# A change to a kernel

A Trainium2 kernel in raw Bass. Each change is traced through the code before it is run; then its result is given, and at the end why.

## The inputs

From the reference program:

~~~python
kernel_name = 'mk_gnn_preln_d1_gnn_r16_673c24'
~~~

The reference program's inputs, by name, type and shape:

~~~text
x: float32 [1024, 512]
src: int32 [16384]
dst: int32 [16384]
L0_gnn_cond: float32 [16, 256, 512]
L0_gnn_bn_w: float32 [512]
L0_gnn_bn_b: float32 [512]
L0_gnn_gcn_in_w: float32 [512, 512]
L0_gnn_gcn_in_b: float32 [512]
L0_gnn_gcn_out_w: float32 [512, 512]
L0_gnn_gcn_out_b: float32 [512]
L0_gnn_Wq: float32 [4, 512, 512]
L0_gnn_Wk: float32 [4, 512, 512]
L0_gnn_Wv: float32 [4, 512, 512]
L0_gnn_Wo: float32 [4, 512, 512]
L0_gnn_ln2_w: float32 [4, 512]
L0_gnn_ln2_b: float32 [4, 512]
L0_gnn_ln3_w: float32 [4, 512]
L0_gnn_ln3_b: float32 [4, 512]
L0_gnn_geglu_w: float32 [4, 512, 4096]
L0_gnn_geglu_b: float32 [4, 4096]
L0_gnn_ffo_w: float32 [4, 2048, 512]
L0_gnn_ffo_b: float32 [4, 512]
~~~

## The kernel

This version passes the check below. Parts that the changes do not touch are left out, as marked.

~~~python
import concourse.bass as bass
from concourse import mybir
from contextlib import ExitStack
def gnn_preln_kernel(
    nc: bass.Bass,
    x: bass.AP,
    src: bass.AP,
    dst: bass.AP,
    condT: bass.AP,
    pieces: bass.AP,
    cols: bass.AP,
    rows: bass.AP,
    out: bass.AP,
):
    f32 = mybir.dt.float32
    f32r = mybir.dt.float32r
    f16 = mybir.dt.float16
# ... lines 18 to 22 left out
    P = 128
    N, D = x.shape
    NT, KC = N // P, D // P
# ... lines 26 to 28 left out
    E = src.shape[0] * src.shape[1]
    CHUNKS = E // P
    HALF = N // 2
# ... lines 32 to 35 left out
    FIRST_PIECES = 10
    COL = {"bn_w": 0, "bn_b": 4, "ln2_w": 8, "ln2_b": 24, "ln3_w": 40, "ln3_b": 56, "geglu_b": 72}
    EPS = 1e-5
    FLUSHES = 3
# ... lines 40 to 45 stand in the diff
    ROUND = 1.5 * 2.0 ** 23
# ... lines 47 to 52 stand in the diff
        def sb(name, shape, dt, where=ctx):
            return where.enter_context(nc.sbuf_tensor(name, shape, dt))
        def sem(name):
            return ctx.enter_context(nc.semaphore(name))
        stage = sb("stage", [P, 2, 1024], f32)
        oT_hi = sb("oT_hi", [P, PAIRS, P], f32r)
        oT_lo = sb("oT_lo", [P, PAIRS, P], f32r)
        o_full = sb("o_full", [P, PAIRS, P], f32)
        full = sb("full", [P, 2, D], f32)
# ... lines 62 to 69 left out
        nmx = sb("nmx", [P, 2], f32)
        rsum = sb("rsum", [P, 2], f32)
        rinv = sb("rinv", [P, 2], f32)
        deg = sb("deg", [P, NT], f32)
        dinv = sb("dinv", [P, NT], f32)
        bn = sb("bn", [P, 8], f32)
        x_stats = sb("x_stats", [P, NT, 6], f32)
        x_mv = sb("x_mv", [P, NT, 2], f32)
        x_veps = sb("x_veps", [P, NT], f32)
# ... lines 79 to 84 stand in the diff
        def overlay(*uses):
            made = []
            for use in uses:
                with ExitStack() as where:
                    made.append([sb(*one, where) for one in use])
            big = max(sum(size(one) for one in use) for use in uses)
            ctx.enter_context(nc.sbuf_tensor(f"room_of_{uses[0][0][0]}", [P, big], mybir.dt.int8))
            return made
        def size(one):
            n = 2 if one[2] in (f16, i16) else 4
            for d in one[1][1:]:
                n *= d
            return n
        (h,), (oh_s, oh_d, iota0, iota1, shift, minus, before, ones16, ind, ge, per_col, need_row), (_, raw0) = overlay(
            [("h", [P, NT, D], f32)],
            [("oh_s", [P, RING, P], f16), ("oh_d", [P, RING, HALF], f16), ("iota0", [P, SLOTS + 1], f16),
             ("iota1", [P, HALF], f16), ("shift", [P, HALF], f16), ("minus", [P, P], f16),
# ... lines 102 to 109 stand in the diff
            [("over_wq_lo", [P, KC, D], f32), ("dig_l", [P, NT, HALF], f32), ("xs_b", [P, NT // 2, D], f32)])
        (at_hi,), cond, xT3 = overlay(
            [("at_hi", [P, NT, N], f32r)],
            [(f"cond{s}_{part}", [P, KC, 2 * M], f32r) for s in range(2) for part in ("hi", "lo")],
            [(f"xT3{s}_{part}", [P, KC, HALF], f32r) for s in range(2) for part in ("hi", "lo")])
        cond_hi, cond_lo, xT3_hi, xT3_lo = cond[0::2], cond[1::2], xT3[0::2], xT3[1::2]
        (at_lo,), (counts,), (z1, x1), (v_hi, v_lo), (wg_hi, wg_lo) = overlay(
            [("at_lo", [P, NT, N], f32r)],
# ... lines 118 to 121 left out
        (x0T,), (oh_s2, oh_d2), (at16,), (xs_2,), (kT_hi, kT_lo, pT), (wf_hi, wf_lo) = overlay(
            [("x0T", [P, KC, N], f32)],
            [("oh_s2", [P, RING, P], f16), ("oh_d2", [P, RING, HALF], f16)],
            [("at16", [P, NT, N], i16)],
            [("xs_2", [P, NT, D], f32)],
            [("kT_hi", [P, 2 * M], f32r), ("kT_lo", [P, 2 * M], f32r),
             ("pT", [P, 4, 2, P], f32r)],
            [("wf_hi", [P, 2, 2, D], f32r), ("wf_lo", [P, 2, 2, D], f32r)])
        (d_low, d_high), (xs_hi,), (at16b,), (pe_, pn, q_sb, z2, xT2_hi, xT2_lo), (f0_hi, f0_lo) = overlay(
            [("d_low", [P, CHUNKS, 32], f16), ("d_high", [P, 32, CHUNKS], f16)],
            [("xs_hi", [P, NT, D], f32r)],
            [("at16b", [P, NT, N], i16)],
            [("p_exp", [P, 2, M], f32), ("p_norm", [P, 2, M], f32), ("q_sb", [P, D], f32),
             ("z2", [P, D], f32), ("xT2_hi", [P, KC, P], f32r), ("xT2_lo", [P, KC, P], f32r)],
            [("f0_hi", [P, 2, N], f32r), ("f0_lo", [P, 2, N], f32r)])
        (xs_lo,), (z3,), (f1_hi, f1_lo) = overlay(
# ... lines 138 to 147 stand in the diff
        yT_lo = w_lo[:, 1:3].rearrange("p a c n -> p (a c n)").rearrange("p (k n) -> p k n", n=N)
        f_hi, f_lo = [f0_hi, f1_hi], [f0_lo, f1_lo]
        pos_in = dig_h[:, 0:2, :].rearrange("p a (c n) -> p (a c) n", n=P)
        strip = ind[:, :, :].rearrange("p b n -> p (b n)")[:, 0:HALF + 3 * P]
        one_of = [ind[:, 3, :], ind[:, 7, :]]
        upto = dig_l[:, 0, :].bitcast(f16).rearrange("p (b n) -> p b n", n=P)
        d5_i = dig_l[:, 1, 0:2 * CHUNKS].bitcast(i32).rearrange("p (a n) -> p a n", a=2)
        blk_i = dig_l[:, 2, 0:CHUNKS].bitcast(i32)
# ... lines 156 to 175 left out
        def low_of(t):
            return dig_l[:, t, 0:HALF // 2].bitcast(i16)
        def low_sum(t):
            return counts[:, t, 0:HALF // 2].bitcast(i16)
        def digit(words):
            return words.bitcast(i16).rearrange("p (n two) -> p n two", two=2)[:, :, 0]
        def xs_of(use, t):
            return xs_2[:, t, :] if use else (xs_a, xs_b)[t // (NT // 2)][:, t % (NT // 2), :]
# ... lines 184 to 189 stand in the diff
        cols_in, ends_in, row_in = sem("cols_in"), sem("ends_in"), sem("row_in")
        stage_in = [sem("stage_in0"), sem("stage_in1")]
        raw_in = sem("raw_in")
        res_in = [sem("res_in0"), sem("res_in1")]
        at_out, at_in, out_done = sem("at_out"), sem("at_in"), sem("out_done")
        waited = sem("waited")
        const_ok, iota_ok, before_ok = sem("const_ok"), sem("iota_ok"), sem("before_ok")
        ends_ok, ind_ok, d5_ok, pay_ok = sem("ends_ok"), sem("ind_ok"), sem("d5_ok"), sem("pay_ok")
        col_mm, col_ok, upto_ok, n_mm, need_ok = (sem("col_mm"), sem("col_ok"), sem("upto_ok"), sem("n_mm"),
# ... lines 199 to 207 stand in the diff
        x0_ok, x0_far, res_ok, x0_mm, x0T_ok = sem("x0_ok"), sem("x0_far"), sem("res_ok"), sem("x0_mm"), sem("x0T_ok")
        bn_ok, bnf_ok, y_far, y_hi, y_lo = sem("bn_ok"), sem("y_far"), sem("bnf_ok"), sem("y_hi"), sem("y_lo")
        c_hi, c_lo = sem("c_hi"), sem("c_lo")
        oh_ok, sign_ok, oh_used, a_hi, a_lo = sem("oh_ok"), sem("sign_ok"), sem("oh_used"), sem("a_hi"), sem("a_lo")
        a_digit, a_low, a_dec = sem("a_digit"), sem("a_low"), sem("a_dec")
        xs_lo_odd, agg_half = sem("xs_lo_odd"), sem("agg_half")
        deg_mm, deg_ok, dinv_ok = sem("deg_mm"), sem("deg_ok"), sem("dinv_ok")
        g_mm, xs_ok, xs_hi_ok, xs_lo_ok, agg_mm, gcn_ok = (
            sem("g_mm"), sem("xs_ok"), sem("xs_hi_ok"), sem("xs_lo_ok"), sem("agg_mm"), sem("gcn_ok"))
        hT_mm = sem("hT_mm")
        w_hi_ok, w_ok = sem("w_hi_ok"), sem("w_ok")
# ... lines 219 to 254 left out
        def _(sp):
            sp.dma_start(ends_i[:, 0, :], src).then_inc(ends_in, 16)
            sp.dma_start(ends_i[:, 1, :], dst).then_inc(ends_in, 16)
            for half in range(2):
                r = slice(half * NT // 2, (half + 1) * NT // 2)
                sp.dma_start(x1[:, r, :], x.rearrange("(t p) d -> p t d", p=P)[:, r, :]).then_inc(x_in[half], 16)
            sp.dma_start(cols_sb[:, :], cols).then_inc(cols_in, 16)
            sp.dma_start(bias_row[:, :], rows[0:1, :].partition_broadcast(P)).then_inc(row_in, 16)
# ... lines 263 to 278 left out
            sp.dma_start(at_s, at16[:, :, :].rearrange("p t n -> p (t n)")).then_inc(at_out, 16)
            for n in range(8, FIRST_PIECES):
                piece(n, n % 2)
            sp.wait_ge(w_ok, FIRST_PIECES)
# ... lines 283 to 288 left out
            sp.dma_start(bias_row[:, :], rows[1:2, :].partition_broadcast(P)).then_inc(row_in, 16)
            with sp.Fori(0, L) as l:
# ... lines 291 to 294 left out
                with sp.Fori(0, MG // 2) as j:
                    for a in range(2):
                        for r in range(4):
                            n = FIRST_PIECES + PIECES * l + 8 * j + 4 * a + r
                            sp.wait_ge(w_ok, n - 1)
                            sp.dma_start(stage[:, r % 2, :], pieces[n]).then_inc(stage_in[r % 2], 16)
                sp.wait_ge(h_bias, GROUPS * l + GROUPS)
                sp.dma_start(bias_row[:, :], rows[bass.ds(2 + l, 1), :].partition_broadcast(P)).then_inc(row_in, 16)
                sp.wait_ge(w_ok, FIRST_PIECES + PIECES * l + PIECES)
# ... lines 304 to 308 left out
            sp.wait_ge(w_ok, FIRST_PIECES + PIECES * L)
            for half, buf in enumerate((xs_a, xs_b)):
                r = slice(half * NT // 2, (half + 1) * NT // 2)
                sp.dma_start(buf[:, :, :], x.rearrange("(t p) d -> p t d", p=P)[:, r, :])\
                  .then_inc(res_in[half], 16)
# ... lines 314 to 320 left out
        def _(pool):
            pool.sem_inc(f_ok, 2)
            pool.sem_inc(x3_ok, 2)
            pool.memset(ident[:, :], 0.0).then_inc(const_ok, 1)
            pool.memset(mhalf[:, :], -0.5).then_inc(const_ok, 1)
            pool.wait_ge(const_ok, 2)
            pool.affine_select(out=ident[:, :], in_=ident[:, :], compare_op=ALU.not_equal, fill=1.0, base=0,
                               pattern=[[-1, P]], channel_multiplier=1).then_inc(const_ok, 1)
            pool.memset(ones16[:, :], 1.0).then_inc(const_ok, 1)
            pool.iota(iota0[:, :], pattern=[[1, SLOTS + 1]], base=0, channel_multiplier=0,
                      allow_small_or_imprecise_dtypes=True).then_inc(iota_ok, 1)
            pool.iota(index[:, :], pattern=[[1, 1]], base=1, channel_multiplier=1,
# ... lines 333 to 340 stand in the diff
                pool.wait_ge(rs, 2 * k + 1)
                pool.tensor_tensor(rstd[:, :], veps[:, :], mhalf[:, 0:1], ALU.pow).then_inc(rs, 1)
            def w_low(n, slot, hi, lo):
                pool.wait_ge(w_hi_ok, n + 1)
                pool.tensor_tensor(lo, stage[:, slot, :], bits(hi), ALU.subtract).then_inc(w_ok, 1)
            pool.wait_ge(d5_ok, 1)
            pool.wait_ge(iota_ok, 1)
            pool.tensor_tensor(d_low[:, :, :], d5[:, 0, :].unsqueeze(2).broadcast_to([P, CHUNKS, 32]),
                               iota0[:, 0:32].unsqueeze(1).broadcast_to([P, CHUNKS, 32]),
                               ALU.subtract).then_inc(d_low_ok, 1)
            for half in range(2):
                part = slice(half * NT // 2, (half + 1) * NT // 2)
                pool.wait_ge(x_ln, NT * half + NT)
                pool.tensor_scalar(x_veps[:, part], x_mv[:, part, 1], EPS, None, ALU.add).then_inc(x_rs, 1)
                pool.wait_ge(x_rs, 4 * half + 1)
                pool.tensor_tensor(x_rstd[:, part], x_veps[:, part], mhalf[:, part], ALU.pow).then_inc(x_rs, 1)
                pool.wait_ge(x_rs, 4 * half + 2)
                pool.tensor_tensor(x_nm[:, part], x_mv[:, part, 0], x_rstd[:, part], ALU.mult).then_inc(x_rs, 1)
                pool.wait_ge(x_rs, 4 * half + 3)
                pool.tensor_scalar(x_nm[:, part], x_nm[:, part], -1.0, None, ALU.mult).then_inc(x_rs, 1)
                if half == 0:
                    w_low(0, 0, attn_place(0, 0, 0), attn_place(1, 0, 0))
            pool.wait_ge(b_ln, 2 * KC)
            pool.tensor_scalar(x_veps[:, 0:KC], x_mv[:, 0:KC, 1], EPS, None, ALU.add).then_inc(b_rs, 1)
            pool.wait_ge(b_rs, 1)
            pool.tensor_tensor(x_veps[:, KC:2 * KC], x_veps[:, 0:KC], mhalf[:, 0:KC], ALU.pow).then_inc(b_rs, 1)
            pool.wait_ge(deg_ok, 1)
            pool.tensor_tensor(dinv[:, :], deg[:, :], mhalf[:, :], ALU.pow).then_inc(dinv_ok, 1)
            def zero_q():
                pool.memset(bits(qbd_hi[:, :, :, :]), 0.0).then_inc(qb_zero, 1)
                pool.memset(bits(qbd_lo[:, :, :, :]), 0.0).then_inc(qb_zero, 1)
            def xs_split(use, step):
                for t in range(0, NT, step):
# ... lines 374 to 382 stand in the diff
                    pool.wait_ge(x2_hi_ok, GROUPS * l + g + 1)
                    pool.tensor_tensor(xT2_lo[:, :, :].rearrange("p k n -> p (k n)"), full[:, 0, :],
                                       bits(xT2_hi[:, :, :].rearrange("p k n -> p (k n)")),
                                       ALU.subtract).then_inc(x2_ok, 1)
                rsqrt(norm0 + 1)
                x2_low(1)
                with pool.Fori(1, GROUPS - 1) as g:
                    rsqrt(norm0 + 2 * g)
# ... lines 391 to 400 left out
                def f_low(j, a, s):
                    half, c = s // 2, s % 2
                    pool.wait_ge(f_hi_ok, 32 * l + 8 * j + 4 * a + s + 1)
                    pool.tensor_tensor(f_lo[a][:, c, half * HALF:(half + 1) * HALF], ff[:, s % 2, :],
                                       bits(f_hi[a][:, c, half * HALF:(half + 1) * HALF]),
                                       ALU.subtract).then_inc(f_ok, 1)
# ... lines 407 to 435 left out
            for t in range(NT):
                pool.wait_ge(y_hi, KC + t + 1)
                pool.tensor_tensor(yT_lo[:, :, t * P:(t + 1) * P],
                                   full[:, t % 2, :].rearrange("p (k n) -> p k n", n=P),
                                   bits(yT_hi[:, :, t * P:(t + 1) * P]), ALU.subtract).then_inc(y_lo, 1)
            xs_split(1, 2)
        @block.scalar
        def _(act):
            def w_high(n, slot, place):
                wait_apart(act, stage_in[slot], 8 * n + (16 if slot == 0 else 8))
                act.activation(place, stage[:, slot, :], ACT.Copy).then_inc(w_hi_ok, 1)
            def cond_high(n, slot, part, raw):
                act.activation(cond_hi[slot][:, 2 * part:2 * part + 2, :].rearrange("p k n -> p (k n)"), raw[:, part, :],
                               ACT.Copy).then_inc(c_hi, 1)
            act.wait_ge(col_mm, 1)
            act.activation(per_col[:, :], ps[:, 0, 0:NT], ACT.Copy).then_inc(col_ok, 1)
            act.activation(deg[:, :], ps[:, 0, 0:NT], ACT.Copy).then_inc(col_ok, 1)
            act.wait_ge(col_ok, 2)
            act.wait_ge(before_ok, 1)
# ... lines 455 to 458 left out
            act.activation(need[0:NT, :], ps[0:NT, 1, 0:1], ACT.Copy, scale=1.0 / P, bias=(P - 1) / 2 / P)\
                .then_inc(need_ok, 1)
            act.wait_ge(need_ok, 1)
            act.activation(need[0:NT, :], need[0:NT, :], ACT.Copy, bias=ROUND).then_inc(need_ok, 1)
            act.wait_ge(need_ok, 2)
            act.activation(need_row[0:NT, :], need[0:NT, 0:1].broadcast_to([NT, P]), ACT.Copy, bias=-ROUND)\
# ... lines 465 to 474 stand in the diff
                               bias=x_nm[:, t:t + 1]).then_inc(x0_ok, 1)
            def x0T_of(t):
                act.wait_ge(x0_mm, t + 1)
# ... lines 478 to 480 left out
            def y_high(k):
                act.wait_ge(bn_ok, 3)
                act.activation(yT_hi[:, k, :], x0T[:, k, :], ACT.Identity, scale=bn[:, k:k + 1],
                               bias=bn[:, KC + k:KC + k + 1]).then_inc(y_hi, 1)
            def y_by_scalar(k):
                act.activation(y_place(k), x0T[:, k, :], ACT.Identity, scale=bn[:, k:k + 1],
                               bias=bn[:, KC + k:KC + k + 1]).then_inc(y_far, 1)
            def xs_high(use, t):
                act.wait_ge(xs_ok, NT * use + t + 1)
                act.activation(xs_hi[:, t, :], xs_of(use, t), ACT.Copy).then_inc(xs_hi_ok, 1)
# ... lines 491 to 495 left out
            def sign(c):
                if c >= RING:
                    act.wait_ge(oh_used, c - RING + 1)
                act.activation(oh_d[:, c % RING, 0:SLOTS + 1], iota0[:, :], ACT.Sign, scale=-1.0,
                               bias=chunk[:, c:c + 1])\
                    .then_inc(sign_ok, 1)
            def signs(first, end):
                for c in range(first, end):
# ... lines 504 to 507 left out
                z1_of(t)
            act.wait_ge(iota_ok, 1)
            act.wait_ge(pos_ok, 4)
# ... lines 511 to 519 stand in the diff
                    y_by_scalar(k)
                y_high(k)
            for t in range(NT):
                first = G_FIRST + 1 + G_STEP * t
                signs(first, min(first + G_STEP, CHUNKS))
# ... lines 525 to 527 left out
            def a_digits(f):
                place = [counts[:, t, HALF:N] if f == 0 else dig_h[:, t, :] for t in range(NT)]
                def cut_at(t):
                    if f == 2:
                        act.wait_ge(a_acc, 2 * t + 2)
# ... lines 533 to 540 stand in the diff
                    if f == 2 and t in (3, 5):
                        high(t // 2 - 1)
                if f == 2:
                    for t in range(2, NT):
# ... lines 545 to 570 left out
            act.wait_ge(agg_half, 1)
# ... lines 572 to 575 left out
            act.wait_ge(agg_mm, NT)
            with act.Fori(0, L) as l:
                def raw_here(n):
                    wait_apart(act, raw_in, 16 * GROUPS * l + 16 * n + 16)
                def v_high(u, mc, slot, bank=V_BANK):
                    act.wait_ge(v_mm, u + 1)
                    act.activation(v_hi[:, slot, mc, :], ps[:, bank, :], ACT.Copy).then_inc(v_hi_ok, 1)
                def k_high(u):
                    act.wait_ge(k_mm, u + 1)
                    act.activation(kT_hi[:, :], ps[:, K_BANK, :], ACT.Copy).then_inc(k_hi_ok, 1)
# ... lines 586 to 589 left out
                def q_copy(g):
                    act.wait_ge(q_mm, g + 1)
                    act.activation(q_sb[:, :], ps[:, Y_BANK, :], ACT.Copy, scale=Q_SCALE).then_inc(q_ok, 1)
# ... lines 593 to 603 left out
                def x3_high(t):
                    act.wait_ge(t3_mm, NT * l + t + 1)
                    wait_apart(act, x3_ok, NT * l + t + 1)
                    for k in range(KC):
                        last = act.activation(full[:, t % 2, k * P:(k + 1) * P],
                                              ps[:, T3_BANK[t], k * P:(k + 1) * P], ACT.Identity,
                                              scale=cols_sb[:, bass.ds(COL["ln3_w"] + KC * l + k, 1)],
                                              bias=cols_sb[:, bass.ds(COL["ln3_b"] + KC * l + k, 1)])
# ... lines 612 to 618 left out
                def unit(u, g, p, par, last=False, first=False, opens_last=False):
# ... lines 620 to 623 left out
                    for b in range(2):
                        e = act.activation(pe_[:, b, :], ps[:, S_BANK, b * M:(b + 1) * M], ACT.Exp,
                                           bias=nmx[:, b:b + 1], accum_out=rsum[:, b:b + 1])
# ... lines 627 to 688 left out
                def gelu(j, a, s, weights=True):
                    b = COL["geglu_b"] + 32 * l + 16 + 4 * j + 2 * a + s % 2
                    wait_apart(act, u_mm, 32 * l + 8 * j + 4 * a + s + 1)
                    act.activation(gel[:, s % 2, :], ps[:, step_bank(j, a, s, 1), :], ACT.Gelu,
                                   bias=cols_sb[:, bass.ds(b, 1)]).then_inc(gel_ok, 1)
                    if weights:
                        w_high(FIRST_PIECES + PIECES * l + 8 * j + 4 * a + 2 + s, s % 2, mlp_place(0, j, a, s))
                def f_high(j, a, s):
                    half, c = s // 2, s % 2
# ... lines 698 to 722 left out
            act.wait_ge(w_ok, FIRST_PIECES + PIECES * L)
# ... lines 724 to 730 left out
            for t in range(NT):
                act.activation(at_hi[:, t, :], at16b[:, t, :], ACT.Copy, bias=FLUSHES * MID_LOW)\
                    .then_inc(a_hi, 1)
            act.wait_ge(a_lo, 2 * NT)
# ... lines 735 to 743 left out
        def _(dve):
# ... lines 745 to 754 left out
                dve.wait_ge(ln, 2 * k + 2)
                dve.wait_ge(rs, 2 * k + 2)
            def norm(k, parts):
                norm_stats(k, parts)
# ... lines 759 to 764 stand in the diff
            dve.tensor_scalar(d5_i[:, 0, :], ends_i[:, 1, :], 31, None, ALU.bitwise_and).then_inc(ends_ok, 1)
            dve.tensor_scalar(d5_i[:, 1, :], ends_i[:, 1, :], 5, None, ALU.logical_shift_right).then_inc(ends_ok, 1)
            dve.wait_ge(ends_ok, 1)
            for b in range(NT):
                last = dve.tensor_scalar(ind[:, b, :], blk_i, float(b), None, ALU.is_equal)
            last.then_inc(ind_ok, 1)
            dve.wait_ge(ends_ok, 4)
            dve.tensor_copy(d5[:, :, :], d5_i).then_inc(d5_ok, 1)
            dve.tensor_scalar(pay_half[:, :, 1], ends_i[:, 1, :], 1.0, -0.5, ALU.add, ALU.mult).then_inc(pay_ok, 1)
            dve.tensor_scalar(pay_half[:, :, 0], low_i[:, :], -0.5, None, ALU.mult).then_inc(pay_ok, 1)
            dve.tensor_scalar(lane_of, iota1[:, 0:P], P + 0.5, None, ALU.subtract).then_inc(pay_ok, 1)
            def x_stats_of(half):
                tiles = range(half * NT // 2, (half + 1) * NT // 2)
                dve.wait_ge(x_in[half], 16)
# ... lines 779 to 782 left out
                dve.wait_ge(x_ln, NT * half + NT // 2)
# ... lines 784 to 797 left out
            dve.tensor_reduce(pos, pos_in.rearrange("p b c -> p c b"), AX.X, ALU.add).then_inc(pos_ok, 1)
            dve.wait_ge(pos_ok, 2)
            dve.tensor_scalar(chunk_up, pos, 1.0 / P, ROUND, ALU.mult, ALU.add).then_inc(pos_ok, 1)
            dve.wait_ge(pos_ok, 3)
            dve.tensor_scalar(chunk[:, :], chunk_up, ROUND, 0.5, ALU.subtract, ALU.add).then_inc(pos_ok, 1)
            dve.wait_ge(pos_ok, 4)
            dve.scalar_tensor_tensor(lane[:, :], chunk[:, :], -float(P), pos, ALU.mult, ALU.add).then_inc(pos_ok, 1)
            def strips():
                dve.memset(strip[:, 0:3 * P], 0.0).then_inc(strip_ok, 1)
                dve.tensor_scalar(strip[:, 3 * P:], iota1[:, :], index[:, 0:1], None, ALU.is_equal).then_inc(strip_ok, 1)
# ... lines 808 to 813 left out
            def batch_stats(half):
                dve.wait_ge(x0T_ok, NT // 2 * (half + 1))
                for k in range(KC):
                    last = dve.bn_stats(x_stats[:, 2 * k + half, :], x0T[:, k, half * HALF:(half + 1) * HALF])
                last.then_inc(b_ln, KC // 2)
                if half:
                    dve.wait_ge(b_ln, KC)
                    for k in range(KC):
                        dve.bn_aggr(x_mv[:, k, :], x_stats[:, 2 * k:2 * k + 2, :].rearrange("p a s -> p (a s)"))\
                            .then_inc(b_ln, 1)
            def batch_scale():
                dve.wait_ge(b_rs, 2)
# ... lines 826 to 830 left out
                dve.tensor_tensor(sh, x_mv[:, 0:KC, 0], sc, ALU.mult).then_inc(bn_ok, 1)
                dve.wait_ge(bn_ok, 2)
                dve.tensor_tensor(sh, cols_sb[:, COL["bn_b"]:COL["bn_b"] + KC], sh, ALU.subtract).then_inc(bn_ok, 1)
            def scatter(c):
                if c >= RING:
                    dve.wait_ge(oh_used, c - RING + 1)
                dve.tensor_scalar(oh_d[:, c % RING, 2 * P:4 * P].bitcast(f32), lane_of, lane[:, c:c + 1],
                                  pay_word[:, c:c + 1], ALU.is_equal, ALU.mult).then_inc(oh_ok, 1)
# ... lines 839 to 844 left out
            def xs_low(t):
                dve.wait_ge(xs_hi_ok, t + 1)
                dve.tensor_tensor(xs_lo[:, t, :], xs_of(0, t), bits(xs_hi[:, t, :]), ALU.subtract).then_inc(xs_lo_ok, 1)
            def first_w_low(n):
                dve.wait_ge(w_hi_ok, n + 1)
                which = max(n - 2, 0) // 2
                dve.tensor_tensor(attn_place(1, which, n % 2), stage[:, n % 2, :], bits(attn_place(0, which, n % 2)),
                                  ALU.subtract).then_inc(w_ok, 1)
# ... lines 853 to 861 stand in the diff
                    .then_inc(bnf_ok, 1)
            def y_low(k):
                if k < 2:
                    dve.wait_ge(bnf_ok, k + 1)
                else:
                    dve.wait_ge(y_far, k - 1)
                dve.wait_ge(y_hi, k + 1)
                dve.tensor_tensor(yT_lo[:, k, :], y_place(k), bits(yT_hi[:, k, :]), ALU.subtract).then_inc(y_lo, 1)
            def scatters(first, end):
                for c in range(first, end):
                    scatter(c)
            x_stats_of(1)
            dve.wait_ge(pay_ok, 3)
            dve.wait_ge(pos_ok, 5)
            scatters(0, 8)
            for t in range(4, NT):
# ... lines 878 to 900 stand in the diff
                    dve.tensor_scalar(ge[0:NT, :], iota0[0:NT, 0:SLOTS], first_c[0:NT, 0:1], None, ALU.is_ge)\
                        .then_inc(ge_ok, 1)
                if c == 64:
                    dve.wait_ge(ge_mm, 1)
                    dve.tensor_scalar(bank_i[0:1, :], ps[0:1, 3, 0:SLOTS], float(HALF), -float(HALF),
                                      ALU.mult, ALU.add).then_inc(bank_ok, 1)
                if c in range(G_FIRST + G_STEP + 4, CHUNKS, G_STEP):
                    xs_low((c - G_FIRST - G_STEP - 4) // G_STEP)
# ... lines 909 to 914 left out
            dve.tensor_tensor(to_1, ps[:, 0, 1:SLOTS + 1], to, ALU.subtract).then_inc(srt_ok, 1)
            dve.tensor_tensor(of, ps[:, 1, 1:SLOTS + 1], of, ALU.subtract).then_inc(srt_ok, 1)
            dve.wait_ge(srt_ok, 4)
            dve.tensor_scalar(upper, to_1, HALF + 1.0, None, ALU.is_ge).then_inc(srt_ok, 1)
            dve.tensor_scalar(w, to_1, 1.0, None, ALU.is_ge).then_inc(srt_ok, 1)
            dve.wait_ge(srt_ok, 6)
            dve.scalar_tensor_tensor(to, upper, -float(HALF), to_1, ALU.mult, ALU.add).then_inc(srt_ok, 1)
            dve.scalar_tensor_tensor(w, upper, DIGIT - 1.0, w, ALU.mult, ALU.add).then_inc(srt_ok, 1)
            dve.wait_ge(srt_ok, 8)
            dve.tensor_scalar(minus_of, of, -1.0, None, ALU.mult).then_inc(srt_ok, 1)
# ... lines 925 to 934 left out
            def take_low(f, t):
                dve.wait_ge(a_digit, NT * f + t + 1)
                if f == 0:
                    dve.scalar_tensor_tensor(low_sum(t), digit(counts[:, t, HALF:N]), -DIGIT, ps[:, t, :],
                                             ALU.mult, ALU.add).then_inc(a_low, 1)
                else:
                    dve.scalar_tensor_tensor(low_of(t), digit(dig_h[:, t, :]), -DIGIT, ps[:, t, :],
                                             ALU.mult, ALU.add).then_inc(a_low, 1)
            def add_middle(t):
                low, high = low_sum(t), counts[:, t, HALF:N]
                dve.wait_ge(a_low, NT + t + 1)
                dve.tensor_tensor(low, low, low_of(t), ALU.add).then_inc(a_acc, 1)
                dve.tensor_tensor(high, digit(high), digit(dig_h[:, t, :]), ALU.add).then_inc(a_acc, 1)
            def at_low(t, use=0):
                dve.wait_ge(a_hi, NT * use + t + 1)
                dve.scalar_tensor_tensor(at_lo[:, t, :], (at16, at16b)[use][:, t, :], FLUSHES * MID_LOW,
                                         bits(at_hi[:, t, :]), ALU.add, ALU.subtract).then_inc(a_lo, 1)
            def add_last(t):
# ... lines 953 to 955 left out
                dve.wait_ge(a_low, NT * FLUSHES - NT + t + 1)
                dve.tensor_tensor(at16[:, t, low], low_of(t), low_sum(t), ALU.add).then_inc(a_dec, 1)
# ... lines 958 to 980 left out
                take_low(last, t)
            add_last(2)
            for t in range(2, NT):
# ... lines 984 to 990 stand in the diff
            dve.wait_ge(c_lo, 2)
            def gcn(use):
                if use:
                    for half in range(2):
                        for t in range(half * NT // 2, (half + 1) * NT // 2):
                            dve.wait_ge(g_mm, NT * use + t + 1)
                            dve.tensor_scalar(xs_of(use, t), ps[:, t, :], dinv[:, t:t + 1], None, ALU.mult)\
                                .then_inc(xs_ok, 1)
                        for t in range(half * NT // 2 + 1, (half + 1) * NT // 2, 2):
# ... lines 1000 to 1008 stand in the diff
                    dve.scalar_tensor_tensor(h[:, t, :], ps[:, t, :], dinv[:, t:t + 1], bias_row[:, :],
                                             ALU.mult, ALU.add).then_inc(gcn_ok, 1)
                    if not use and t == 1:
                        dve.wait_ge(gcn_ok, 1)
                        norm_stats(0, [h[:, 0, :]])
                    if use:
                        dve.wait_ge(gcn_ok, NT + t + 1)
                        dve.wait_ge(x1_ok, t + 1)
                        dve.tensor_tensor(h[:, t, :], h[:, t, :], z_end(t), ALU.add).then_inc(res_ok, 1)
            def z2_of(g, k, place=z2):
                norm_wait(k)
                dve.tensor_scalar(place[:, :], h[:, g, :], mv[:, 0:1], rstd[:, 0:1],
                                  ALU.subtract, ALU.mult).then_inc(z2_ok, 1)
# ... lines 1022 to 1024 left out
            with dve.Fori(0, L) as l:
                norm0 = 2 * NT * l
                def v_low(u, mc, slot, bank=V_BANK):
                    dve.wait_ge(v_hi_ok, u + 1)
                    dve.tensor_tensor(v_lo[:, slot, mc, :], ps[:, bank, :], bits(v_hi[:, slot, mc, :]),
                                      ALU.subtract).then_inc(v_ok, 1)
# ... lines 1031 to 1227 left out
        def _(pe):
            def product(bank, steps, first=True, last=True):
                n = len(steps)
                for i, (l_hi, l_lo, r_hi, r_lo) in enumerate(steps):
                    pe.matmul(bank, l_hi, r_hi, start=(first and i == 0), stop=False)
                    pe.matmul(bank, l_hi, r_lo, start=False, stop=False)
                    end = pe.matmul(bank, l_lo, r_hi, start=False, stop=(last and i == n - 1))
                return end
            pe.wait_ge(const_ok, 4)
# ... lines 1237 to 1251 left out
            pe.wait_ge(before_ok, 1)
# ... lines 1253 to 1272 left out
            for c in range(CHUNKS):
# ... lines 1274 to 1277 left out
                    last = pe.matmul(ps[:, a, 0:SLOTS + 1], codes[:, :, 1 - a], oh_d[:, c % RING, 0:SLOTS + 1],
                                     start=(c == 0), stop=(c == CHUNKS - 1))
                last.then_inc(oh_used, 1)
                if c == 7:
# ... lines 1282 to 1288 stand in the diff
                    last.then_inc(deg_mm, 1)
                if c == 48:
                    pe.wait_ge(ge_ok, 1)
                    pe.matmul(ps[0:1, 3, 0:SLOTS], ones16[0:NT, 0:1], ge[0:NT, :], start=True, stop=True)\
                        .then_inc(ge_mm, 1)
                if c in range(G_FIRST, G_FIRST + G_STEP * NT, G_STEP):
                    t = (c - G_FIRST) // G_STEP
                    if t == 0:
                        pe.wait_ge(y_lo, KC)
                        pe.wait_ge(w_ok, 2)
# ... lines 1299 to 1315 left out
            pe.wait_ge(const_ok, 6)
            for j in range(FLUSH * FLUSHES):
                if j % FLUSH == 0:
                    open_sums(j // FLUSH)
                if j % RING == 0:
                    _, at = nc.values_load_multi_w_load_instructions(
                        bank_i[0:1, j:j + RING], engines=[mybir.EngineType.PE], min_val=0, max_val=N // P * HALF - HALF,
# ... lines 1323 to 1325 left out
                if coded_by_scalar(j):
                    pe.wait_ge(code_ok, codes_by_scalar(j))
                pe.wait_ge(oh_ok, n + 1)
# ... lines 1329 to 1364 stand in the diff
                def k_product(u, p, slot):
                    r = slice(p * P, (p + 1) * P)
                    product(ps[:, K_BANK, :], [(w_hi[:, 1, k, r], w_lo[:, 1, k, r],
                                                cond_hi[slot][:, k, :], cond_lo[slot][:, k, :])
# ... lines 1369 to 1437 left out
                def mlp_product(j, a, s, v, r=slice(0, HALF)):
                    half, c = s // 2, s % 2
# ... lines 1440 to 1565 left out
def _arrays(inputs):
    import numpy as np
    a = {n.replace("L0_gnn_", ""): np.asarray(v) for n, v in inputs.items()}
    D = a["x"].shape[1]
    P, L = 128, a["Wq"].shape[0]
# ... lines 1571 to 1584 left out
    rows = np.concatenate([a["gcn_in_b"][None], a["ffo_b"], a["gcn_out_b"][None]])
# ... lines 1586 to 1602 left out
~~~

## The check

Each version is built for the chip and then run in the instruction-level simulator with its race detector on. The run must end, and the outputs must be finite and agree with the reference within bounds. A version can fail by a data race, a semaphore race, a deadlock, NaN or inf, wrong values, a read of memory that it has not written, or a refusal by the build. The simulator fills memory that was never written with NaN and refuses most reads of bytes that still belong to an earlier tile.

## Change 1, to the kernel above

~~~diff
--- before.py
+++ after.py
@@ -40,6 +40,7 @@
     FLUSH = (CHUNKS + NT - 1) // FLUSHES
     SLOTS = CHUNKS + NT
     RING = 8
+    HEAVY, PICKS = 1024.0, 32
     G_FIRST, G_STEP = 15, 14
     DIGIT, MID_LOW, MID_HIGH = 5776.0, 2880.0, 2880.0
     SHIFT, MINUS = 545.0, -238.5
@@ -47,6 +48,7 @@
     Q_SCALE = 0.125
     assert NT == GROUPS and L * 32 == 128 and FLUSH * FLUSHES == CHUNKS + NT - 1 and CHUNKS == P
     assert MID_LOW == MID_HIGH
+    assert (E + N) * (1 + 2.0 ** -8) < HEAVY * (PICKS - 1)
     assert P * SHIFT * MINUS == -(MID_LOW + DIGIT * MID_HIGH) and FLUSH * P + 1 <= 2 * MID_LOW + 1
     assert (FLUSH * P + 1) * DIGIT - DIGIT * MID_HIGH - MID_LOW < 2.0 ** 24 and MID_LOW + DIGIT * MID_HIGH < 2.0 ** 24
     with ExitStack() as ctx:
@@ -79,6 +81,11 @@
         x_rstd = sb("x_rstd", [P, NT], f32)
         index = sb("index", [P, 1], f32)
         need = sb("need", [P, 1], f32)
+        rows_sum = sb("rows_sum", [P, NT], f32)
+        heavy = sb("heavy", [P, NT], f16)
+        seat = sb("seat", [P, NT], f32)
+        seats = sb("seats", [P, PICKS], f32)
+        steps = sb("steps", [P, 32], f32)
         x_nm = sb("x_nm", [P, NT], f32)
         first_c = sb("first_c", [P, 1], f32)
         start_c = sb("start_c", [P, NT], f32)
@@ -102,8 +109,10 @@
              ("before", [P, P], f16), ("ones16", [P, P], f16), ("ind", [P, NT, P], f16),
              ("ge", [P, SLOTS], f16), ("per_col", [P, NT], f16), ("need_row", [P, P], f16)],
             [("over_h", [P, 2, 1024], f32), ("raw0", [P, 2, 1024], f32)])
-        (w_hi,), (_, dig_h, xs_a) = overlay(
+        (w_hi,), (_, pick1, lo_c1, xs_c1), (_, dig_h, xs_a) = overlay(
             [("w_hi", [P, 4, KC, D], f32r)],
+            [("over_w", [P, KC, D], f32), ("pick1", [P, NT, PICKS], f32r), ("lo_c1", [P, N], f32r),
+             ("xs_c1", [P, D], f32r)],
             [("over_wq_hi", [P, KC, D], f32), ("dig_h", [P, NT, HALF], f32), ("xs_a", [P, NT // 2, D], f32)])
         (w_lo,), (_, dig_l, xs_b) = overlay(
             [("w_lo", [P, 4, KC, D], f32r)],
@@ -138,10 +147,13 @@
             [("xs_lo", [P, NT, D], f32r)],
             [("z3", [P, NT, D], f32)],
             [("f1_hi", [P, 2, N], f32r), ("f1_lo", [P, 2, N], f32r)])
-        (ends_i, low_i, pay, d5, chunk, lane, srt, bank_i), (qbd_hi, qbd_lo), (gel, ff) = overlay(
+        (ends_i, low_i, pay, d5, chunk, lane, srt, bank_i), (pick0, lo_c0, xs_c0, later, ones_u), (
+            qbd_hi, qbd_lo), (gel, ff) = overlay(
             [("ends_i", [P, 2, CHUNKS], i32), ("low_i", [P, CHUNKS], i32), ("pay", [P, 2, CHUNKS], f32),
              ("d5", [P, 2, CHUNKS], f16), ("chunk", [P, CHUNKS], f32),
              ("lane", [P, CHUNKS], f32), ("srt", [P, 4, SLOTS], f32), ("bank_i", [P, SLOTS], i32)],
+            [("pick", [P, NT, PICKS], f32r), ("lo_c", [P, N], f32r), ("xs_c", [P, D], f32r), ("later", [P, P], f16),
+             ("ones_u", [P, P], f16)],
             [("qbd_hi", [P, PAIRS, 2, P], f32r), ("qbd_lo", [P, PAIRS, 2, P], f32r)],
             [("gel", [P, 2, D], f32), ("ff", [P, 2, D], f32)])
         yT_hi = w_hi[:, 1:3].rearrange("p a c n -> p (a c n)").rearrange("p (k n) -> p k n", n=N)
@@ -184,6 +196,8 @@
         ps = ctx.enter_context(nc.psum_tensor("ps", [P, 8, 512], f32))
         sums = ps[:, :, :].rearrange("p a n -> p (a n)")
         K_BANK, V_BANK, S_BANK, T_BANK, PV_BANK, X_BANK, Y_BANK = 0, 1, 2, 3, 4, 6, 7
+        stairs = dig_l[:, 3, 0:33]
+        pick, lo_c, xs_c = (pick0, pick1), (lo_c0, lo_c1), (xs_c0, xs_c1)
         pos, chunk_up = ps[:, 7, 0:CHUNKS], ps[:, 7, CHUNKS:2 * CHUNKS]
         at_s = nc.dram_tensor("at_s", [P, NT * N], i16, kind="Internal").ap()
         x_in = [sem("x_in0"), sem("x_in1")]
@@ -199,9 +213,11 @@
                                                   sem("need_ok"))
         strip_ok, a_acc = sem("strip_ok"), sem("a_acc")
         start_mm, start_ok, rank_mm, pos_ok = sem("start_mm"), sem("start_ok"), sem("rank_mm"), sem("pos_ok")
+        heavy_ok, order_mm, seat_ok, pick_ok, pick_mm, picked = (
+            sem("heavy_ok"), sem("order_mm"), sem("seat_ok"), sem("pick_ok"), sem("pick_mm"), sem("picked"))
         code_ok, square_ok = sem("code_ok"), sem("square_ok")
         ge_ok, ge_mm, bank_ok, srt_ok = sem("ge_ok"), sem("ge_mm"), sem("bank_ok"), sem("srt_ok")
-        d_apart_ok, d_low_ok, d_oh_ok, b_ln, b_rs = sem("d_apart_ok"), sem("d_low_ok"), sem("d_oh_ok"), sem("b_ln"), sem("b_rs")
+        d_apart_ok, steps_ok, stairs_ok, d_low_ok, d_oh_ok, b_ln, b_rs = sem("d_apart_ok"), sem("steps_ok"), sem("stairs_ok"), sem("d_low_ok"), sem("d_oh_ok"), sem("b_ln"), sem("b_rs")
         ln = sem("ln")
         rs = sem("rs")
         x_ln, x_rs, x1_ok, x_end_ok = sem("x_ln"), sem("x_rs"), sem("x1_ok"), sem("x_end_ok")
@@ -333,8 +349,13 @@
                       allow_small_or_imprecise_dtypes=True).then_inc(iota_ok, 1)
             pool.iota(iota1[:, :], pattern=[[1, HALF]], base=1, channel_multiplier=0,
                       allow_small_or_imprecise_dtypes=True).then_inc(iota_ok, 1)
+            pool.iota(steps[:, :], pattern=[[-2, 32]], base=1, channel_multiplier=0,
+                      allow_small_or_imprecise_dtypes=True).then_inc(steps_ok, 1)
             pool.memset(shift[:, :], SHIFT).then_inc(const_ok, 1)
             pool.memset(minus[:, :], MINUS).then_inc(const_ok, 1)
+            pool.iota(seats[:, :], pattern=[[1, PICKS]], base=1, channel_multiplier=0,
+                      allow_small_or_imprecise_dtypes=True).then_inc(iota_ok, 1)
+            pool.memset(ones_u[:, :], 1.0).then_inc(const_ok, 1)
             def rsqrt(k):
                 wait_apart(pool, ln, 2 * k + 2)
                 pool.tensor_scalar(veps[:, :], mv[:, 1:2], EPS, None, ALU.add).then_inc(rs, 1)
@@ -374,9 +395,9 @@
                     pool.wait_ge(xs_hi_ok, NT * use + t + 1)
                     pool.tensor_tensor(xs_lo[:, t, :], xs_of(use, t), bits(xs_hi[:, t, :]), ALU.subtract)\
                         .then_inc(xs_lo_ok, 1)
-            pool.wait_ge(a_lo, NT)
+            rsqrt(0)
+            pool.wait_ge(agg_mm, NT)
             zero_q()
-            rsqrt(0)
             with pool.Fori(0, L) as l:
                 norm0 = 2 * NT * l
                 def x2_low(g):
@@ -465,10 +486,11 @@
                 .then_inc(need_ok, 1)
             def d_apart(first, end):
                 for v in range(first, end):
-                    last = act.activation(d_high[:, v, :], d5[:, 1, :], ACT.Copy, bias=-float(v))
+                    last = act.activation(d_high[:, v, :], d5[:, 1, :], ACT.Sign, scale=2.0, bias=steps[:, v:v + 1])
                 last.then_inc(d_apart_ok, 1)
             act.wait_ge(d5_ok, 1)
-            d_apart(0, 20)
+            act.wait_ge(steps_ok, 1)
+            d_apart(0, 18)
             def z1_of(t):
                 act.wait_ge(x_rs, 4)
                 act.activation(z1[:, t, :], x1[:, t, :], ACT.Identity, scale=x_rstd[:, t:t + 1],
@@ -511,9 +533,9 @@
             signs(0, 8)
             for t in range(4):
                 x0T_of(t)
-            d_apart(20, 32)
             for t in range(4, NT):
                 x0T_of(t)
+            d_apart(18, 32)
             signs(8, G_FIRST + 1)
             for k in range(KC):
                 if k >= 2:
@@ -533,8 +555,8 @@
                     act.activation(place[t], ps[:, t, :], ACT.Copy, bias=ROUND, scale=1 / DIGIT).then_inc(a_digit, 1)
                 def high(t):
                     act.wait_ge(a_dec, t + 1)
-                    act.activation(at_hi[:, t, :], at16[:, t, :], ACT.Copy, bias=FLUSHES * MID_LOW)\
-                        .then_inc(a_hi, 1)
+                    act.activation(at_hi[:, t, :], at16[:, t, :], ACT.Copy, bias=FLUSHES * MID_LOW,
+                                   accum_out=rows_sum[:, t:t + 1]).then_inc(a_hi, 1)
                 act.wait_ge(oh_used, CHUNKS + FLUSH * (f + 1))
                 for t in range(NT):
                     cut_at(t)
@@ -759,6 +781,7 @@
                 norm_wait(k)
             dve.wait_ge(iota_ok, 3)
             dve.tensor_scalar(before[:, :], iota1[:, 0:P], index[:, 0:1], None, ALU.is_gt).then_inc(before_ok, 1)
+            dve.tensor_scalar(later[:, :], iota1[:, 0:P], index[:, 0:1], None, ALU.is_gt).then_inc(before_ok, 1)
             dve.wait_ge(ends_in, 32)
             dve.tensor_scalar(blk_i, ends_i[:, 0, :], 7, None, ALU.logical_shift_right).then_inc(ends_ok, 1)
             dve.tensor_scalar(low_i[:, :], ends_i[:, 0, :], P - 1, None, ALU.bitwise_and).then_inc(ends_ok, 1)
@@ -853,9 +876,6 @@
             def low_equal():
                 dve.wait_ge(d_low_ok, 1)
                 dve.tensor_scalar(d_low[:, :, :], d_low[:, :, :], 0.0, None, ALU.is_equal).then_inc(d_oh_ok, 1)
-            def high_equal():
-                dve.wait_ge(d_apart_ok, 2)
-                dve.tensor_scalar(d_high[:, :, :], d_high[:, :, :], 0.0, None, ALU.is_equal).then_inc(d_oh_ok, 1)
             def y_of(k):
                 dve.wait_ge(bn_ok, 3)
                 dve.tensor_scalar(y_place(k), x0T[:, k, :], bn[:, k:k + 1], bn[:, KC + k:KC + k + 1], ALU.mult, ALU.add)\
@@ -878,23 +898,27 @@
                 z1_by_vector(t)
             low_equal()
             batch_stats(0)
-            scatters(8, 11)
             batch_stats(1)
-            dve.wait_ge(w_ok, 1)
-            first_w_low(1)
-            high_equal()
-            scatters(11, G_FIRST + 1)
+            scatters(8, G_FIRST + 1)
             batch_scale()
             for k in range(2):
                 y_of(k)
-            for k in range(KC):
+            for k in range(2):
+                y_low(k)
+            dve.wait_ge(w_ok, 1)
+            first_w_low(1)
+            for k in range(2, KC):
                 y_low(k)
             for c in range(G_FIRST + 1, CHUNKS):
                 scatter(c)
                 if c == G_FIRST + 6:
                     dve.wait_ge(deg_mm, 1)
+                    dve.tensor_scalar(stairs[0:32, 0:32], ps[0:32, 2, 0:32], 0.5, None, ALU.mult).then_inc(stairs_ok, 1)
+                    dve.tensor_scalar(stairs[0:32, 32:33], ps[0:32, 2, 0:1], -0.5, None, ALU.mult).then_inc(stairs_ok, 1)
+                    dve.wait_ge(stairs_ok, 2)
                     for q in range(4):
-                        last = dve.tensor_scalar(deg[32 * q:32 * q + 32, :], ps[0:32, 2, q:32:4], 1.0, None, ALU.add)
+                        last = dve.scalar_tensor_tensor(deg[32 * q:32 * q + 32, :], stairs[0:32, q:32:4], 1.0,
+                                                        stairs[0:32, q + 1:33:4], ALU.add, ALU.subtract)
                     last.then_inc(deg_ok, 1)
                 if c == 40:
                     strips()
@@ -984,7 +1008,28 @@
                 if t + 1 < NT:
                     add_last(t + 1)
                 at_low(t)
-            for n in range(4, FIRST_PIECES):
+            def pick_rows(use):
+                dve.wait_ge(seat_ok, 1)
+                dve.wait_ge(iota_ok, 4)
+                dve.tensor_tensor(pick[use][:, :, :], seats[:, :].unsqueeze(1).broadcast_to([P, NT, PICKS]),
+                                  seat[:, :].unsqueeze(2).broadcast_to([P, NT, PICKS]), ALU.is_equal)\
+                    .then_inc(pick_ok, 1)
+            def take_picked(use, n):
+                dve.wait_ge(pick_mm, 3 * use + n + 1)
+                out = xs_c[use][0:PICKS, :] if n == 2 else lo_c[use][0:PICKS, n * HALF:(n + 1) * HALF]
+                dve.tensor_copy(out, ps[0:PICKS, NT - 1, :]).then_inc(picked, 1)
+            dve.wait_ge(a_hi, NT)
+            dve.tensor_scalar(heavy[:, :], rows_sum[:, :], HEAVY, None, ALU.is_ge).then_inc(heavy_ok, 1)
+            first_w_low(4)
+            dve.wait_ge(order_mm, 1)
+            dve.wait_ge(heavy_ok, 1)
+            dve.scalar_tensor_tensor(seat[:, :], ps[:, NT - 1, 0:NT], 1.0, heavy[:, :], ALU.add, ALU.mult)\
+                .then_inc(seat_ok, 1)
+            pick_rows(0)
+            for n in range(5, 8):
+                first_w_low(n)
+                take_picked(0, n - 5)
+            for n in range(8, FIRST_PIECES):
                 first_w_low(n)
             for part in range(2):
                 cond_low(0, 0, part, raw0)
@@ -1000,9 +1045,13 @@
                             dve.wait_ge(xs_hi_ok, NT * use + t + 1)
                             dve.tensor_tensor(xs_lo[:, t, :], xs_of(use, t), bits(xs_hi[:, t, :]), ALU.subtract)\
                                 .then_inc(xs_lo_odd, 1)
+                    pick_rows(1)
+                    take_picked(1, 0)
                     for t in range(NT):
                         dve.wait_ge(x_end_ok, t + 1)
                         dve.scalar_tensor_tensor(z_end(t), z_end(t), 0.0, x_end(t), ALU.max, ALU.add).then_inc(x1_ok, 1)
+                    for n in range(1, 3):
+                        take_picked(1, n)
                 dve.wait_ge(row_in, 16 if use == 0 else 16 * (L + 2))
                 for t in range(NT):
                     dve.wait_ge(agg_mm, NT * use + t + 1)
@@ -1282,7 +1331,8 @@
                     for t in range(4, NT):
                         x_transpose(t)
                 if c == G_FIRST:
-                    pe.wait_ge(d_oh_ok, 2)
+                    pe.wait_ge(d_oh_ok, 1)
+                    pe.wait_ge(d_apart_ok, 2)
                     for e in range(CHUNKS):
                         last = pe.matmul(ps[0:32, 2, 0:32], d_low[:, e, :], d_high[:, :, e], start=(e == 0),
                                          stop=(e == CHUNKS - 1))
@@ -1329,36 +1379,93 @@
                 pe.matmul(sums[:, bass.ds(at[j % RING], HALF)], s_place[:, slot, :], d_place[:, slot, :],
                           start=False, stop=False, skip_group_check=True).then_inc(oh_used, 1)
             def aggregate(use):
+                spare = NT - 1
                 def one(s, t):
                     r = slice(t * P, (t + 1) * P)
-                    return product(ps[:, t, :], [(at_hi[:, s, r], at_lo[:, s, r], xs_hi[:, s, :], xs_lo[:, s, :])],
-                                   first=(s == 0), last=(s == NT - 1))
+                    pe.matmul(ps[:, t, :], at_hi[:, s, r], xs_hi[:, s, :], start=(s == 0), stop=False)
+                    return pe.matmul(ps[:, t, :], at_hi[:, s, r], xs_lo[:, s, :], start=False, stop=False)
+                def half(t, which):
+                    for s in range(which * NT // 2, (which + 1) * NT // 2):
+                        last = one(s, t)
+                    return last
+                def lower(t):
+                    pe.matmul(ps[:, t, :], lo_c[use][0:PICKS, t * P:(t + 1) * P], xs_c[use][0:PICKS, :],
+                              start=False, stop=True).then_inc(agg_mm, 1)
                 def has(s):
+                    pe.wait_ge(a_hi, NT * use + s + 1)
                     if use:
                         pe.wait_ge((xs_lo_ok, xs_lo_odd)[s % 2], (NT if s % 2 == 0 else 0) + s // 2 + 1)
-                        pe.wait_ge(a_lo, NT + s + 1)
                     else:
-                        pe.wait_ge(a_lo, s + 1)
                         pe.wait_ge(xs_lo_ok, s + 1)
                 def free(t):
                     if use:
                         pe.wait_ge(xs_ok, NT * use + t + 1)
                     else:
                         pe.wait_ge(a_low, NT * FLUSHES - NT + t + 1)
-                for s, tiles in ((0, range(0, 6)), (1, range(0, 6)), (0, range(6, NT)), (1, range(6, NT)),
-                                 (2, range(NT)), (3, range(NT))):
+                def order():
+                    free(spare)
+                    pe.wait_ge(const_ok, 7)
+                    pe.wait_ge(before_ok, 2)
+                    pe.wait_ge(heavy_ok, 1)
+                    pe.matmul(ps[:, spare, 0:NT], later[:, :], heavy[:, :], start=True, stop=False)
+                    for n in range(1, NT):
+                        last = pe.matmul(ps[:, spare, n:NT], ones_u[:, :], heavy[:, 0:NT - n], start=False,
+                                         stop=(n == NT - 1))
+                    last.then_inc(order_mm, 1)
+                def gather(n):
+                    if n == 0:
+                        free(spare)
+                        pe.wait_ge(pick_ok, use + 1)
+                        pe.wait_ge(a_lo, NT * use + NT)
+                    else:
+                        pe.wait_ge(picked, 3 * use + n)
+                    for s in range(NT):
+                        rows = xs_hi[:, s, :] if n == 2 else at_lo[:, s, n * HALF:(n + 1) * HALF]
+                        last = pe.matmul(ps[0:PICKS, spare, :], pick[use][:, s, :], rows, start=(s == 0),
+                                         stop=(s == NT - 1))
+                    last.then_inc(pick_mm, 1)
+                for s, tiles in ((0, range(0, 6)), (1, range(0, 6)), (0, range(6, spare)), (1, range(6, spare)),
+                                 (2, range(spare)), (3, range(spare))):
                     has(s)
                     for t in tiles:
                         if s == 0:
                             free(t)
-                        last = one(s, t)
-                last.then_inc(agg_half, 1)
+                        one(s, t)
+                    if use and (s, len(tiles)) == (1, 6):
+                        gather(0)
+                if use:
+                    gather(1)
                 for s in range(NT // 2, NT):
                     has(s)
-                for t in range(NT):
-                    for s in range(NT // 2, NT):
-                        last = one(s, t)
-                    last.then_inc(agg_mm, 1)
+                if use == 0:
+                    half(0, 1)
+                    half(1, 1)
+                    order()
+                    for t in range(2, 5):
+                        half(t, 1)
+                        gather(t - 2)
+                    half(5, 1)
+                    pe.wait_ge(picked, 3)
+                    half(spare, 0).then_inc(agg_half, 1)
+                    for t in range(0, 6):
+                        lower(t)
+                    half(6, 1)
+                    lower(6)
+                    half(spare, 1)
+                    lower(spare)
+                else:
+                    half(0, 1)
+                    gather(2)
+                    half(1, 1)
+                    pe.wait_ge(picked, 6)
+                    lower(0)
+                    lower(1)
+                    for t in range(2, spare):
+                        half(t, 1)
+                        lower(t)
+                    for which in range(2):
+                        half(spare, which)
+                    lower(spare)
             aggregate(0)
             pe.wait_ge(gcn_ok, V_BANK + 2)
             with pe.Fori(0, L) as l:
~~~

### Trace

1. The diff in order, with no judgement.
   - Constants: `HEAVY, PICKS = 1024.0, 32`, plus an assert on them.
   - New SBUF: `rows_sum`, `heavy`, `seat`, `seats`, `steps`.
   - `w_hi` overlay: a middle use with `pick1`, `lo_c1`, `xs_c1`.
   - `ends_i` overlay: a second use with `pick0`, `lo_c0`, `xs_c0`, `later`, `ones_u`.
   - `stairs = dig_l[:, 3, 0:33]`. Semaphores heavy/order/seat/pick/picked/steps/stairs.
   - Pool: iotas for `steps` and `seats`, memset of `ones_u`; `rsqrt(0)` and `zero_q()` reordered, the latter behind `agg_mm` NT.
   - Scalar: `d_apart` becomes a Sign, split 18/14; `high` gets `accum_out`.
   - Vector: `later`; `high_equal` removed; scatter and `y_low` reordered; degree from `stairs`; row picking.
   - PE: waits at `c == G_FIRST`; `aggregate` rewritten, with bank 7 as spare.

2. Assert. E = 128*128 = 16384 and N = 1024, so 17408*1.0039 is about 17476, below 1024*31 = 31744. At most 17 rows are heavy, so 32 seats hold them. Closed.

3. `ends_i` overlay bytes. The first use is 1024 + 512 + 1024 + 512 + 512 + 512 + 2176 + 544 = 6816. In the second use `pick` ends at 1024, `lo_c` at 5120, `xs_c` at 7168; `later` and `ones_u` take 7168 to 7680. Does the early write of `ones_u` or `later` hit the edge lists? No: both lie above 6816. `pick0` lands on `ends_i` only after `seat_ok`, when edge coding is over. The qbd use is zeroed only after `pool.wait_ge(agg_mm, NT)`, and the last `lower` of use 0 has then run.

4. Counts. `const_ok`: ident, mhalf, affine_select, ones16, shift, minus make 6, and `ones_u` makes 7. `wait_ge(const_ok, 6)` still covers shift and minus, and `order` waits for 7. `iota_ok`: iota0, index, iota1, then seats make 4, so `wait_ge(iota_ok, 4)` is met. `before_ok` reaches 2.

5. Degree arithmetic. `steps[v] = 1 - 2v`, so Sign(2d + 1 - 2v) is +1 for d >= v and -1 otherwise, never 0. The matmul gives S[l, v] = #(d>=v) - #(d<v) over edges with low digit l. Half the difference S[v] - S[v+1] is the count at v. S[32] = -S[0], which column 32 stores as -0.5*S[0]. Slices: q=0 gives 0:32:4 and 1:33:4, q=3 gives 3:32:4 and 4:33:4, eight columns each. `(a + 1) - b` is the degree plus one. The outputs start at partitions 0, 32, 64, 96 and both inputs at 0. The vector engine waits for `stairs_ok` 2 before reading. `deg` is right.

6. Where do the bytes of `stairs` live? The overlay is `[("w_lo", [P, 4, KC, D])]` against `over_wq_lo` [P, KC, D], `dig_l` [P, NT, HALF], `xs_b`. D is 512, since `per bank` outputs are `ps[:, t, :]` of 512 columns, and KC is 4. `over_wq_lo` is 2048 words, so `dig_l` starts at word 2048 of `w_lo`, exactly at `w_lo[:, 1]`. It spans 8*512 = 4096 words, that is `w_lo[:, 1:3]`.
   The kept line `yT_lo = w_lo[:, 1:3]...rearrange("p (k n) -> p k n", n=N)` names the same 4096 words. `dig_l[:, 3, 0:33]` is words 1536 to 1568 of them. With n = 1024, that is k = 1, n = 512 to 544. So `stairs` is `yT_lo[0:32, 1, 512:545]`.

7. Is `yT_lo` live when `stairs` is written? The vector queue runs `for k in range(2): y_low(k)`, then k = 2 and 3, all before `for c in range(G_FIRST + 1, CHUNKS)`. `y_low(1)` writes `yT_lo[:, 1, :]` whole. At `c == G_FIRST + 6`, c = 21, the two `stairs` writes follow. Nothing printed rewrites `yT_lo` before the first-layer product; the only later writer printed is the pool loop near the end, for use 1.

8. Is it read after c = 21? PE gates the node products by `if c in range(G_FIRST, G_FIRST + G_STEP * NT, G_STEP)`, with `pe.wait_ge(y_lo, KC)` at t = 0. Trips: t = 0 at c = 15, t = 1 at 29, t = 4 at 71, t = 7 at 113. The product's own lines are left out, but the wait on all four `y_lo` counts shows it consumes `yT_lo`, and the xs columns are produced one node tile per trip. Tile 4 is nodes 512 to 639, so at c = 71 it reads the overwritten columns. The earlier scratch views `upto`, `d5_i` and `blk_i` in `dig_l` are all used before `y_low`; `stairs` is the one used after it.

9. Could this be a race instead? The vector engine waits for `stairs_ok` 2 before scatter 22, and PE at c = 71 has passed scatter counts beyond that. The write after `y_low(1)` has many vector instructions and the `deg_mm` wait in between. The conflict is ordered, so the wrong bytes arrive on every schedule. They are written and finite, so there is no NaN.

10. Size of the damage. About 16384/32 = 512 edges share a low digit, so `stairs` holds values up to about ±256. `yT_lo` should hold the small rounding remainder of a normalised activation. Up to 32 features of nodes 512 to 544 thus get errors of up to hundreds, multiplied by the weights, into `xs`, then through aggregation into `h` of their neighbours. This exceeds any sensible bound.

11. Remaining places. `order` waits for `heavy_ok`, which needs only `a_hi` NT; `seat` needs `order_mm`; `gather(0)` needs `pick_ok` and `a_lo`; `gather(1)` and `gather(2)` wait for `picked` 1 and 2; `half(spare, 0)` waits for 3. No cycle shows in the printed lines, and the scalar lines with the w_high calls around 541-570 are left out. In `order`, the first matmul has start=True and columns 0:8, and later ones accumulate on columns it wrote, which matches the `first_mm` behaviour of the Trainium skill's PSUM page. `pick1`, `lo_c1`, `xs_c1` lie in `w_hi[:, 1]` and are written after all `g_mm` of use 1, when `yT_hi` is spent. The `y_low` order still brings `y_lo` to KC before c = 15 on PE needs it; the vector scatters up to 15 come earlier.

12. Weighing. The certain fault is the overlap of `stairs` with the live `yT_lo[:, 1, 512:545]`. It is ordered by semaphores, so neither a race nor a hang is expected first. The forecast is finite but wrong outputs. What remains uncertain is the unprinted product lines and whether the simulator treats these bytes as another tensor's.

Verdict before the run: it gives wrong values (chance of passing: 6 in 100).

### Result

The version failed with a data race.

~~~text
RaceCondition: Single-core race (core 0)
WRITE(dig_l) without proper synchronization with prior op WRITE(w_lo) which is DVE instruction #88, but this WRITE is only synchronized with DVE instructions through #86.
Prior Instruction I-2600 : DVE TensorTensor wait:S[y_hi]>=2 out=[dt.float32r@w_lo_set+3072:[[8192, 128], [1, 1024]]] in=[dt.float32@x1_set+1024:[[4096, 128], [1, 1024]], dt.float32@w_hi_set+3072:[[8192, 128], [1, 1024]]] op=AluOpType.subtract  update:S[y_lo]++1
Current Instruction I-2623 : DVE TensorScalarPtr wait:S[deg_mm]>=1 out=[dt.float32@dig_l_set+1536:[[4096, 32], [1, 32]]] in=[dt.float32@ps_set+1024:[[4096, 32], [1, 32]], 0.5] op0=AluOpType.mult reverse0=False op1=AluOpType.bypass reverse1=False apply_transpose=False is_tensor_scalar_addr=False is_scalar_tensor_tensor=False is_tensor_tensor_scan=False negate_second_output=False  update:S[stairs_ok]++1
~~~

## Trying a fix

Steps 6 to 8 found this overlap; step 9's claim that it is ordered fails. I-2600 is `y_low(1)`, DVE #88, writing `w_lo` words 3072 to 4095; I-2623 writes `dig_l` from word 1536, which is `w_lo` word 3584. Waiting on `deg_mm` covers DVE only through #86.

~~~diff
--- before.py
+++ after.py
@@ -197,5 +197,5 @@
         sums = ps[:, :, :].rearrange("p a n -> p (a n)")
         K_BANK, V_BANK, S_BANK, T_BANK, PV_BANK, X_BANK, Y_BANK = 0, 1, 2, 3, 4, 6, 7
-        stairs = dig_l[:, 3, 0:33]
+        stairs = x_stats[:, :, :].rearrange("p t s -> p (t s)")[:, 0:33]
         pick, lo_c, xs_c = (pick0, pick1), (lo_c0, lo_c1), (xs_c0, xs_c1)
         pos, chunk_up = ps[:, 7, 0:CHUNKS], ps[:, 7, CHUNKS:2 * CHUNKS]
~~~

`x_stats` has 48 fp32 words per partition, enough for 33, and costs no space. Its `bn_aggr` reads bring `b_ln` to 8; Pool waits for that before `b_rs` reaches 2, and `batch_scale` waits for 2 before the loop. `stairs` is therefore ordered after them, and `yT_lo` stays intact. The risks are a use of `x_stats` in left-out lines and a second fault in the rewritten aggregation; the printed waits there look complete. Chance of passing: 82 in 100.

The patched version passed the check.

The run confirms that the check passes with `stairs` in `x_stats`; the patched version was not run on a chip. The patch cures the fault: no live bytes are shared, and nothing printed is given up. One reading in the cause is off: the reach to #86 likely comes from `dve.wait_ge(bnf_ok, k + 1)` in `y_low(1)`, since no wait printed for PE before `deg_mm` counts a vector increment later than that of `scatter(15)`, which comes before both `y_of` calls. That no left-out line needs `x_stats` rests on the pass.

## Why change 1 failed

The rule comes from the message: two overlapping writes of the vector engine need a semaphore path or an explicit drain between them, and queue order does not count. PE increments `deg_mm` before it reaches `pe.wait_ge(y_lo, KC)`, so that increment carries nothing about `y_low(1)`.

Before the change no such write existed: the degree went from PSUM straight into `deg`. The later writes of `take_low` into `dig_l` follow `a_digit`, which follows PE's wait on `y_lo`.

A chip would likely be harmed too, though not by the reported pair as such: even in perfect order, `stairs` replaces part of `yT_lo`, which the `y_lo` wait marks as input to later node products. The product lines are not printed and no run shows those values. For the write pair alone, the stale case that the Trainium skill's VectorE page measures is a read after a write, so it is no evidence about this pair.

The trace in hindsight. Steps 6 and 7 found the right bytes and the right two writers. Step 7 is too narrow in calling the pool loop the only later writer printed: `take_low` writes `low_of(t)`, which also lies in `dig_l` and so in the bytes of `yT_lo`, though this has no part in the reported race. Step 8 has the same gap where it calls `stairs` the one scratch view in `dig_l` used after `y_low`.

Step 9 went wrong: "The conflict is ordered". It took the distance of "many vector instructions and the `deg_mm` wait" for an order, without tracing which vector increments that wait carries. `scatter(21)` asks only for `oh_used` of 14, which PE also gives before its `y_lo` wait. Nothing else printed between `y_low(1)` and the `stairs` write waits on `y_lo`.

Step 12 repeated the error with "ordered by semaphores, so neither a race nor a hang is expected first". The race is met at the write, before any wrong value could reach an output. The value damage of step 10 is plausible but not run. The patched version passed, so no second fault was hidden from the check, and the recounted sizes in step 3 hold.

To carry over. When a change puts scratch into an overlay, ask whether the bytes under it are still needed, and, whether they are or not, follow each overlapping pair of accesses of which the later is a write to a wait whose increment comes after the earlier access completed, same-engine pairs included (there an explicit drain between the two serves too); beyond the issuer's own work, a wait such as `deg_mm` proves only what its issuer had waited for before incrementing it.
